# Extension of the TensorEngine warm-up ahead of the first attention layer with 32×32 tiled matmuls

A Trainium2 kernel in raw Bass, reviewed for correctness before it was run.

## The reference

~~~python
import numpy as np
import jax
import jax.numpy as jnp
def _softmax(x, axis=-1):
    return jax.nn.softmax(x, axis=axis)
def _gelu(x):
    return jax.nn.gelu(x, approximate=True)
def _silu(x):
    return jax.nn.silu(x)
def _sigmoid(x):
    return jax.nn.sigmoid(x)
def _layernorm(x, axis=-1, eps=1e-05):
    m = jnp.mean(x, axis=axis, keepdims=True)
    v = jnp.var(x, axis=axis, keepdims=True)
    return (x - m) / jnp.sqrt(v + eps)
def _scatter_add(tgt, idx, src, axis=0):
    return tgt.at[idx].add(src)
def _segment_sum(src, seg, n):
    return jax.ops.segment_sum(src, seg, n)
kernel_name = 'mk_flamingo_gated_d2_seqx_r4_644b22'
def setup_inputs(seed: int=0):
    np.random.seed(seed)
    _w = jnp.asarray
    def _rec_inputs():
        import jax
        import jax.numpy as jnp
        _rk = jax.random.key(seed)
        x = -0.0002928 + 1 * jax.random.normal(jax.random.fold_in(_rk, 1), (8, 256, 256), jnp.float32)
        _lenS = 256 - jax.random.randint(jax.random.fold_in(_rk, 7), (8,), 0, max(1, 256 // 4) + 1, jnp.int32)
        _lenS2 = 77 - jax.random.randint(jax.random.fold_in(_rk, 8), (8,), 0, max(1, 77 // 4) + 1, jnp.int32)
        _ctx_1024P = jax.random.normal(jax.random.fold_in(_rk, 11), (8, 16, 256), jnp.float32)
        _ctx_1024c = jax.random.dirichlet(jax.random.fold_in(_rk, 511), 0.3 * jnp.ones((16,), jnp.float32), (8, 77))
        _ctx_1024t = jnp.einsum('bsk,bkd->bsd', _ctx_1024c, _ctx_1024P)
        _ctx_1024t = _ctx_1024t * jax.lax.rsqrt(jnp.mean(jnp.square(_ctx_1024t)) + 1e-12) * 0.953939
        ctx_1024 = 4.13588e-05 + 0.999923 * (_ctx_1024t + 0.3 * jax.random.normal(jax.random.fold_in(_rk, 611), (8, 77, 256), jnp.float32))
        _g = jax.random.normal(jax.random.fold_in(_rk, 9001), (2, 2), jnp.float32)
        _g = jnp.sign(_g) * jnp.maximum(jnp.abs(_g), 1.0) + (_g == 0) * 1.0
        g_xattn = _g[0]
        g_ffn = _g[1]
        return (x, ctx_1024, g_xattn, g_ffn)
    x, ctx_1024, g_xattn, g_ffn = _rec_inputs()
    def _L0_xattn_setup():
        import jax, jax.numpy as jnp
        import numpy as np
        HIDDEN = 256
        NUM_HEADS = 16
        HEAD_DIM = HIDDEN // NUM_HEADS
        key = jax.random.key(seed)
        k1, k2, k3, k4, k5, k6 = jax.random.split(key, 6)
        B, SQ, SKV = (4, 256, 512)
        s = HIDDEN ** (-0.5)
        return {'xq': jax.random.normal(k1, (B, SQ, HIDDEN), jnp.float32), 'xkv': jax.random.normal(k2, (B, SKV, HIDDEN), jnp.float32), 'Wq': jax.random.normal(k3, (HIDDEN, HIDDEN), jnp.float32) * s, 'Wkv': jax.random.normal(k4, (2 * HIDDEN, HIDDEN), jnp.float32) * s, 'Wout': jax.random.normal(k5, (HIDDEN, HIDDEN), jnp.float32) * s, 'bout': jax.random.normal(k6, (HIDDEN,), jnp.float32) * 0.01}
    _L0_xattn_all = _L0_xattn_setup()
    _L0_xattn_in = {k: v for k, v in _L0_xattn_all.items() if k in ('Wq', 'Wkv', 'Wout', 'bout')}
    del _L0_xattn_all
    def _L0_ffn_setup():
        import jax, jax.numpy as jnp
        import numpy as np
        D_MODEL = 256
        D_FF = 704
        N_EXPERTS = 8
        key = jax.random.key(seed)
        k_in, k1, k2, k3 = jax.random.split(key, 4)
        scale = 0.02
        inputs = jax.random.normal(k_in, (4, N_EXPERTS * 512, D_MODEL), dtype=jnp.float32)
        w1 = jax.random.normal(k1, (N_EXPERTS, D_MODEL, D_FF), dtype=jnp.float32) * scale
        w3 = jax.random.normal(k3, (N_EXPERTS, D_MODEL, D_FF), dtype=jnp.float32) * scale
        w2 = jax.random.normal(k2, (N_EXPERTS, D_FF, D_MODEL), dtype=jnp.float32) * scale
        return {'inputs': inputs, 'w1': w1, 'w3': w3, 'w2': w2}
    _L0_ffn_all = _L0_ffn_setup()
    _L0_ffn_in = {k: v for k, v in _L0_ffn_all.items() if k in ('w1', 'w3', 'w2')}
    del _L0_ffn_all
    def _L1_xattn_setup():
        import jax, jax.numpy as jnp
        import numpy as np
        import math
        D_MODEL = 256
        NUM_HEADS = 16
        D_K = D_MODEL // NUM_HEADS
        def _split_heads(x):
            B, S, D = x.shape
            return x.reshape(B, S, NUM_HEADS, D_K).transpose(0, 2, 1, 3)
        key = jax.random.key(seed)
        ks = jax.random.split(key, 11)
        B, S, D = (2, 512, D_MODEL)
        scale = 1.0 / math.sqrt(D)
        inp = {'Q': jax.random.normal(ks[0], (B, S, D), jnp.float32), 'K': jax.random.normal(ks[1], (B, S, D), jnp.float32), 'V': jax.random.normal(ks[2], (B, S, D), jnp.float32), 'W_q': jax.random.normal(ks[3], (D, D), jnp.float32) * scale, 'b_q': jax.random.normal(ks[4], (D,), jnp.float32) * scale, 'W_k': jax.random.normal(ks[5], (D, D), jnp.float32) * scale, 'b_k': jax.random.normal(ks[6], (D,), jnp.float32) * scale, 'W_v': jax.random.normal(ks[7], (D, D), jnp.float32) * scale, 'b_v': jax.random.normal(ks[8], (D,), jnp.float32) * scale, 'W_o': jax.random.normal(ks[9], (D, D), jnp.float32) * scale, 'b_o': jax.random.normal(ks[10], (D,), jnp.float32) * scale}
        return inp
    _L1_xattn_all = _L1_xattn_setup()
    _L1_xattn_in = {k: v for k, v in _L1_xattn_all.items() if k in ('W_q', 'b_q', 'W_k', 'b_k', 'W_v', 'b_v', 'W_o', 'b_o')}
    del _L1_xattn_all
    def _L1_ffn_setup():
        import jax, jax.numpy as jnp
        import numpy as np
        import math
        D_MODEL = 256
        D_FF = 1024
        NUM_EXPERTS = 8
        NUM_SHARED = 1
        E_ROUTED = NUM_EXPERTS - NUM_SHARED
        TOP_K = 2
        CAP_FACTOR = 1.25
        B, S = (4, 512)
        T = B * S
        CAPACITY = math.ceil(CAP_FACTOR * T * TOP_K / E_ROUTED)
        SHARED_SCALE = 1.0
        def _layernorm(x, g, b, eps=1e-05):
            mu = jnp.mean(x, axis=-1, keepdims=True)
            var = jnp.mean((x - mu) ** 2, axis=-1, keepdims=True)
            return (x - mu) * jax.lax.rsqrt(var + eps) * g + b
        key = jax.random.key(seed)
        ks = jax.random.split(key, 10)
        s = 0.02
        return {'x': jax.random.normal(ks[0], (B, S, D_MODEL), dtype=jnp.float32), 'ln_g': jnp.ones((D_MODEL,), jnp.float32), 'ln_b': jnp.zeros((D_MODEL,), jnp.float32), 'Wr': jax.random.normal(ks[1], (D_MODEL, E_ROUTED), jnp.float32) * s, 'W1': jax.random.normal(ks[2], (E_ROUTED, D_MODEL, D_FF), jnp.float32) * s, 'W3': jax.random.normal(ks[3], (E_ROUTED, D_MODEL, D_FF), jnp.float32) * s, 'W2': jax.random.normal(ks[4], (E_ROUTED, D_FF, D_MODEL), jnp.float32) * s, 'W1s': jax.random.normal(ks[5], (D_MODEL, D_FF), jnp.float32) * s, 'W3s': jax.random.normal(ks[6], (D_MODEL, D_FF), jnp.float32) * s, 'W2s': jax.random.normal(ks[7], (D_FF, D_MODEL), jnp.float32) * s}
    _L1_ffn_all = _L1_ffn_setup()
    _L1_ffn_in = {k: v for k, v in _L1_ffn_all.items() if k in ('ln_g', 'ln_b', 'Wr', 'W1', 'W3', 'W2', 'W1s', 'W3s', 'W2s')}
    del _L1_ffn_all
    return {'x': x, 'ctx_1024': ctx_1024, 'g_xattn': g_xattn, 'g_ffn': g_ffn, 'L0_xattn_Wq': _L0_xattn_in['Wq'], 'L0_xattn_Wkv': _L0_xattn_in['Wkv'], 'L0_xattn_Wout': _L0_xattn_in['Wout'], 'L0_xattn_bout': _L0_xattn_in['bout'], 'L0_ffn_w1': _L0_ffn_in['w1'], 'L0_ffn_w3': _L0_ffn_in['w3'], 'L0_ffn_w2': _L0_ffn_in['w2'], 'L1_xattn_W_q': _L1_xattn_in['W_q'], 'L1_xattn_b_q': _L1_xattn_in['b_q'], 'L1_xattn_W_k': _L1_xattn_in['W_k'], 'L1_xattn_b_k': _L1_xattn_in['b_k'], 'L1_xattn_W_v': _L1_xattn_in['W_v'], 'L1_xattn_b_v': _L1_xattn_in['b_v'], 'L1_xattn_W_o': _L1_xattn_in['W_o'], 'L1_xattn_b_o': _L1_xattn_in['b_o'], 'L1_ffn_ln_g': _L1_ffn_in['ln_g'], 'L1_ffn_ln_b': _L1_ffn_in['ln_b'], 'L1_ffn_Wr': _L1_ffn_in['Wr'], 'L1_ffn_W1': _L1_ffn_in['W1'], 'L1_ffn_W3': _L1_ffn_in['W3'], 'L1_ffn_W2': _L1_ffn_in['W2'], 'L1_ffn_W1s': _L1_ffn_in['W1s'], 'L1_ffn_W3s': _L1_ffn_in['W3s'], 'L1_ffn_W2s': _L1_ffn_in['W2s']}
def reference(x, ctx_1024, g_xattn, g_ffn, L0_xattn_Wq, L0_xattn_Wkv, L0_xattn_Wout, L0_xattn_bout, L0_ffn_w1, L0_ffn_w3, L0_ffn_w2, L1_xattn_W_q, L1_xattn_b_q, L1_xattn_W_k, L1_xattn_b_k, L1_xattn_W_v, L1_xattn_b_v, L1_xattn_W_o, L1_xattn_b_o, L1_ffn_ln_g, L1_ffn_ln_b, L1_ffn_Wr, L1_ffn_W1, L1_ffn_W3, L1_ffn_W2, L1_ffn_W1s, L1_ffn_W3s, L1_ffn_W2s):
    import jax
    import jax.numpy as jnp
    def _L0_xattn_ref(xq, xkv, Wq, Wkv, Wout, bout):
        import jax, jax.numpy as jnp
        import numpy as np
        HIDDEN = 256
        NUM_HEADS = 16
        HEAD_DIM = HIDDEN // NUM_HEADS
        B, SQ, H = xq.shape
        SKV = xkv.shape[1]
        scale = HEAD_DIM ** (-0.5)
        q = (xq @ Wq.T).reshape(B, SQ, NUM_HEADS, HEAD_DIM)
        kv = (xkv @ Wkv.T).reshape(B, SKV, 2, NUM_HEADS, HEAD_DIM)
        k, v = (kv[:, :, 0], kv[:, :, 1])
        att = jax.nn.softmax(jnp.einsum('bxhd,byhd->bhxy', q, k) * scale, axis=-1)
        x = jnp.einsum('bhxy,byhd->bxhd', att, v).reshape(B, SQ, H)
        return x @ Wout.T + bout
    def _L0_ffn_ref(inputs, w1, w3, w2):
        import jax, jax.numpy as jnp
        import numpy as np
        D_MODEL = 256
        D_FF = 704
        N_EXPERTS = 8
        B, T, D = inputs.shape
        E = w1.shape[0]
        C = T // E
        x = inputs.reshape(B, E, C, D)
        gate = jnp.einsum('becd,edf->becf', x, w1)
        up = jnp.einsum('becd,edf->becf', x, w3)
        h = jax.nn.silu(gate) * up
        out = jnp.einsum('becf,efd->becd', h, w2)
        return out.reshape(B, T, D)
    def _L1_xattn_ref(Q, K, V, W_q, b_q, W_k, b_k, W_v, b_v, W_o, b_o):
        import jax, jax.numpy as jnp
        import numpy as np
        import math
        D_MODEL = 256
        NUM_HEADS = 16
        D_K = D_MODEL // NUM_HEADS
        def _split_heads(x):
            B, S, D = x.shape
            return x.reshape(B, S, NUM_HEADS, D_K).transpose(0, 2, 1, 3)
        q = _split_heads(Q @ W_q.T + b_q)
        k = _split_heads(K @ W_k.T + b_k)
        v = _split_heads(V @ W_v.T + b_v)
        scores = jnp.einsum('bhqd,bhkd->bhqk', q, k) / jnp.sqrt(jnp.float32(D_K))
        probs = jax.nn.softmax(scores, axis=-1)
        out = jnp.einsum('bhqk,bhkd->bhqd', probs, v)
        B, H, S, dk = out.shape
        out = out.transpose(0, 2, 1, 3).reshape(B, S, H * dk)
        return out @ W_o.T + b_o
    def _L1_ffn_ref(x, ln_g, ln_b, Wr, W1, W3, W2, W1s, W3s, W2s):
        import jax, jax.numpy as jnp
        import numpy as np
        import math
        D_MODEL = 256
        D_FF = 1024
        NUM_EXPERTS = 8
        NUM_SHARED = 1
        E_ROUTED = NUM_EXPERTS - NUM_SHARED
        TOP_K = 2
        CAP_FACTOR = 1.25
        B, S = (4, 512)
        T = B * S
        CAPACITY = math.ceil(CAP_FACTOR * T * TOP_K / E_ROUTED)
        SHARED_SCALE = 1.0
        def _layernorm(x, g, b, eps=1e-05):
            mu = jnp.mean(x, axis=-1, keepdims=True)
            var = jnp.mean((x - mu) ** 2, axis=-1, keepdims=True)
            return (x - mu) * jax.lax.rsqrt(var + eps) * g + b
        Bx, Sx, D = x.shape
        Tn = Bx * Sx
        h = _layernorm(x, ln_g, ln_b).reshape(Tn, D)
        logits = h @ Wr
        top_vals, top_idx = jax.lax.top_k(logits, TOP_K)
        gates = jax.nn.softmax(top_vals, axis=-1)
        idx = top_idx.T.reshape(-1)
        gat = gates.T.reshape(-1)
        tok = jnp.tile(jnp.arange(Tn), TOP_K)
        onehot = jax.nn.one_hot(idx, E_ROUTED, dtype=jnp.int32)
        pos = jnp.sum(jnp.cumsum(onehot, axis=0) * onehot, axis=-1) - 1
        keep = pos < CAPACITY
        pos_c = jnp.where(keep, pos, CAPACITY)
        xe = jnp.zeros((E_ROUTED, CAPACITY, D), h.dtype).at[idx, pos_c].set(h[tok], mode='drop')
        a = jnp.einsum('ecd,edf->ecf', xe, W1)
        b = jnp.einsum('ecd,edf->ecf', xe, W3)
        ye = jnp.einsum('ecf,efd->ecd', jax.nn.silu(a) * b, W2)
        out_slots = ye[jnp.clip(idx, 0, E_ROUTED - 1), jnp.clip(pos_c, 0, CAPACITY - 1)]
        out_slots = out_slots * (gat * keep.astype(gat.dtype))[:, None]
        routed = jnp.zeros((Tn, D), h.dtype).at[tok].add(out_slots)
        shared = jax.nn.silu(h @ W1s) * (h @ W3s) @ W2s
        out = routed + SHARED_SCALE * shared
        return out.reshape(Bx, Sx, D)
    x = x + jnp.tanh(g_xattn[0]) * _L0_xattn_ref(_layernorm(x, axis=-1), ctx_1024, L0_xattn_Wq, L0_xattn_Wkv, L0_xattn_Wout, L0_xattn_bout)
    x = x + jnp.tanh(g_ffn[0]) * _L0_ffn_ref(_layernorm(x, axis=-1), L0_ffn_w1, L0_ffn_w3, L0_ffn_w2)
    x = x + jnp.tanh(g_xattn[1]) * _L1_xattn_ref(_layernorm(x, axis=-1), ctx_1024, ctx_1024, L1_xattn_W_q, L1_xattn_b_q, L1_xattn_W_k, L1_xattn_b_k, L1_xattn_W_v, L1_xattn_b_v, L1_xattn_W_o, L1_xattn_b_o)
    x = x + jnp.tanh(g_ffn[1]) * _L1_ffn_ref(_layernorm(x, axis=-1), L1_ffn_ln_g, L1_ffn_ln_b, L1_ffn_Wr, L1_ffn_W1, L1_ffn_W3, L1_ffn_W2, L1_ffn_W1s, L1_ffn_W3s, L1_ffn_W2s)
    return x
_drawn_inputs = setup_inputs
def setup_inputs(seed=0):
    import zlib
    import numpy as np
    out = dict(_drawn_inputs(seed))
    spreads = {'g_ffn': (-1.0, 0.6), 'L1_ffn_ln_g': (1.0, 0.6), 'L1_ffn_ln_b': (0.0, 0.8)}
    factors = {'L0_xattn_bout': 8.0,
     'L0_ffn_w1': 3.151,
     'L0_ffn_w3': 3.123,
     'L0_ffn_w2': 3.11,
     'L1_xattn_b_q': 4.65,
     'L1_xattn_b_k': 8.0,
     'L1_ffn_Wr': 3.819,
     'L1_ffn_W1': 3.352,
     'L1_ffn_W3': 3.322,
     'L1_ffn_W2': 3.318}
    for name, (base, spread) in spreads.items():
        noise = np.random.default_rng([zlib.crc32(name.encode()), seed]).standard_normal(out[name].shape)
        drawn = base * np.exp(spread * noise) if base else spread * noise
        out[name] = jnp.asarray(drawn.astype(out[name].dtype))
    for name, factor in factors.items():
        out[name] = (out[name] * factor).astype(out[name].dtype)
    return out
~~~

## The kernel before

This version passed the check below.

Parts that the change does not touch are left out, as marked.

~~~python
from contextlib import ExitStack
import numpy as np
import concourse.bass as bass
from concourse import mybir
ALU = mybir.AluOpType
ACT = mybir.ActivationFunctionType
F32 = mybir.dt.float32
F32R = mybir.dt.float32r
I32 = mybir.dt.int32
AX_X = mybir.AxisListType.X
P = 128
B, S, D = 8, 256, 256
KT = D // P
HALVES = S // P
T = B * HALVES
KV, H, HD = 77, 16, 16
HT = H // KT
SC = KV * HT
PT = -(-SC // P)
KP = PT * P // HT
ROW_TILES = 4
HG = HT // ROW_TILES
KC = KV * HG
VW = P + HT
HALF_KEYS = B * KV // 2
WARM = 9
VT = -(-B * KV // P)
V_GROUPS = (((0,), (1, 2), (3, 4)), ((4,), (0, 1), (2, 3)))
# ... lines 29 to 32 left out
FT = F1 // P
SLOTS = E1 * CAP
ROW = D + 1
XE_ROWS = 6144
NOWHERE = 8192
TT, TR = 6, CAP // 6
TR_EVEN = TR // 16 * 16
HC = CAP // 2
EPS = 1e-5
PIECE = 512
Q, K, V, O = range(4)
def flamingo_program(nc, x, ctx_t, attn_w, rows, cols, gates, router_w, w_first, w_second, xe, ye, v_d, out):
    with ExitStack() as scope:
        def sem(name):
            return scope.enter_context(nc.semaphore(name))
        def psum(name, shape):
            return scope.enter_context(nc.psum_tensor(name, shape, F32))
# ... lines 50 to 55 left out
        xe = nc.dram_tensor("slot_rows", [XE_ROWS, ROW], F32, kind="Internal").ap()
# ... lines 57 to 62 left out
        yh = sb("yh", [P, T, ROW])
        ident = sb("ident", [P, P])
        before = sb("before", [P, P])
        ones = sb("ones", [P, P])
        earlier = sb("earlier", [P, 2, E1, T])
        head_mask = sb("head_mask", [P, HT])
# ... lines 69 to 165 left out
        bank_p = [psum(f"bank_p{i}", [P, 512]) for i in range(2)]
        banks = [bank[0][:], bank[1][:], score[0][:, 0:512], score[0][:, 512:], score[1][:, 0:512], score[1][:, 512:],
                 bank_p[0][:], bank_p[1][:]]
        last_banks = (bank_p[0], bank_p[1], bank[0], bank[1])
# ... lines 170 to 215 left out
        HID_FREE = 2
# ... lines 217 to 219 left out
        SHARED_CHUNKS = B * S // PIECE
        EARLY = SHARED_CHUNKS - 1
        GU_SHARED = 0
        GU_ROUTED = GU_SHARED + FT * EARLY
        GU_LATE = GU_ROUTED + 2 * FT * E1
        STREAM = E1 + 2
        YR_FREE = 2
        assert XE_ROWS * ROW % (P * B) == 0 and XE_ROWS * ROW // P // B <= T * ROW and XE_ROWS >= (E1 + 1) * CAP
        def mm3(o, a_hi, a_lo, b_hi, b_lo, start, stop):
            nc.tensor.matmul(o, a_hi, b_hi, start=start, stop=False)
            nc.tensor.matmul(o, a_hi, b_lo, start=False, stop=False)
            return nc.tensor.matmul(o, a_lo, b_hi, start=False, stop=stop)
        def piece13_slot_load(x1, f):
            return E0 + (2 * x1 if f < 4 else x1) + 1
# ... lines 234 to 263 left out
        def _(sp):
# ... lines 265 to 394 left out
            with sp.Fori(0, E1 - 1) as e:
                expert_loads(e, True)
            expert_loads(E1 - 1, False)
            sp.wait_ge(xet_psum, 4 * (E1 + 1))
            sp.wait_ge(home_ready, E1 + 1)
            sp.wait_ge(y_stored, 16 * TT * E1)
            ye_rows = ye[0:2 * T * P, :].rearrange("(k t p) d -> p k t d", k=2, p=P)
            for q in range(4):
                for k in range(2):
                    sp.dma_start(yg4(k, q), ye_rows[:, k, 4 * q:4 * q + 4, :]).then_inc(gathered[q], 16)
            for c in range(3):
                sp.wait_ge(final, 4 * c + 4)
                sp.dma_start(out[:, 4 * c:4 * c + 4, :], xs[:, 4 * c:4 * c + 4, :]).then_inc(stored, 16)
            sp.wait_ge(ys_done, T - 1)
            sp.dma_start(out[:, T - 4:T - 1, :], xs[:, T - 4:T - 1, :]).then_inc(stored, 16)
            sp.wait_ge(ys_done, T)
            sp.dma_start(out[:, T - 1:, :], xs[:, T - 1:, :]).then_inc(stored, 16)
            sp.wait_ge(stored, 5 * 16)
        @block.tensor
        def _(pe):
            def transpose4(o, src):
                for kt in range(KT):
                    for h in range(HALVES):
                        last = nc.tensor.transpose(o[:, kt * S + h * P:kt * S + (h + 1) * P],
                                                   src[:, h, kt * P:(kt + 1) * P], ident[:])
                return last
            def keys(dt, half, o):
                for kt in range(KT):
                    last = nc.tensor.matmul(o, wa[:, kt, K, dt * P:(dt + 1) * P],
                                            ctx_all[:, kt, half * HALF_KEYS:(half + 1) * HALF_KEYS], start=kt == 0, stop=kt == KT - 1)
                return last
            def key_bank(dt, half):
                return score[dt][:, half * 512:half * 512 + HALF_KEYS]
            def norm_t(g):
                pe.wait_ge(xn_ready, g + 1)
                if isinstance(g, int) and g == 0:
                    pe.wait_ge(masked, 2)
                transpose4(bank[0], xn).then_inc(xnt_psum, 1)
            def norm2_t(g):
                pe.wait_ge(xn2_ready, g + 1)
                transpose4(bank[0], xn2).then_inc(xn2t_psum, 1)
            def route_logits(g, o):
                pe.wait_ge(stage_ready, staged(1, g))
                for h in range(HALVES):
                    for kt in range(KT):
                        last = nc.tensor.matmul(o[:, h * 8:h * 8 + 8], stage[:, kt, h * P:(h + 1) * P], rw[:, kt, :],
                                                start=kt == 0, stop=kt == KT - 1)
                last.then_inc(logit_psum, 1)
            def scores(g, par, u, first):
                dt, qt = unit(g, u)
                if u == 2 or u == 0 and not first:
                    pe.wait_ge(sub_done, 4 * g + u)
                for hg in range(ROW_TILES):
                    rows = slice(hg * HG * HD, (hg + 1) * HG * HD)
                    last = nc.tensor.matmul(score_tiles(u)[:, hg, :], q_t[rows, par, dt, qt * P:(qt + 1) * P],
                                            kb[rows, par, dt, :], start=True, stop=True)
                last.then_inc(s_psum, 1)
            def prob_transposes(g, u):
                pe.wait_ge(exp_done, 4 * g + u + 1)
                if not (isinstance(g, int) and g == 0 and u == 0):
                    pe.wait_ge(pt_ready, 8 * g + 2 * u)
                for grp, tiles in enumerate(((0, 1, 2), (3, 4))):
                    for i, j in enumerate(tiles):
                        last = nc.tensor.transpose(bank_p[grp][:, i * P:(i + 1) * P], prob[u][:, j * P:(j + 1) * P], ident[:])
                    last.then_inc(pt_psum, 1)
            def weighted_values(g, dt):
                pe.wait_ge(pt_ready, 8 * g + 4 * dt + (6 if isinstance(g, int) and g == B and dt == 0 else 4))
                pe.wait_ge(v_in[dt], 16 * HT * (g + 1))
                for qt in range(HALVES):
                    for j in range(PT):
                        last = nc.tensor.matmul(bank[1][:, qt * VW:(qt + 1) * VW], prob_t[:, dt * PT + j, qt * P:(qt + 1) * P],
                                                v_blk[:, dt * PT + j, :], start=j == 0, stop=j == PT - 1)
                last.then_inc(pv_psum, 1)
            def out_transposes(g):
                pe.wait_ge(oq_ready, KT * g + KT)
                transpose4(bank[0], o_q).then_inc(ot_psum, 1)
            def project_out(g, o):
                pe.wait_ge(ot_ready, g + 1)
                for qt in range(HALVES):
                    for dt in range(KT):
                        last = nc.tensor.matmul(o[:, qt * D:(qt + 1) * D], o_t[:, dt, qt * P:(qt + 1) * P],
                                                wa[:, dt, O, :], start=dt == 0, stop=dt == KT - 1)
                last.then_inc(o_psum, 1)
            def queries(g):
                pe.wait_ge(xnt_ready, g + 1)
                for dt in range(KT):
                    for kt in range(KT):
                        last = nc.tensor.matmul(bank[0][:, dt * S:(dt + 1) * S], wa[:, kt, Q, dt * P:(dt + 1) * P],
                                                xn_t[:, kt, :], start=kt == 0, stop=kt == KT - 1)
                last.then_inc(q_psum, 1)
            def values(layer, i, o):
                for c, t in enumerate(V_GROUPS[layer][i]):
                    for kt in range(KT):
                        last = nc.tensor.matmul(o[0:v_tile_rows(t), c * D:(c + 1) * D], ctx_all[:, kt, t * P:t * P + v_tile_rows(t)],
                                                wa[:, kt, V, :], start=kt == 0, stop=kt == KT - 1)
                last.then_inc(v_psum, 1)
            def attention_step(layer, b, n, par):
                g = b + B * layer
                start = layer == 0 and n == 0
                some = n != 0
                two = n is None or n >= 2
                three = n is None or n >= 3
                final_step = n == B - 1
                pe.wait_ge(qt_ready, KT * g + KT)
                pe.wait_ge(kb_ready, g + 1)
                if not (layer == 1 and n == 0):
                    scores(g, par, 0, start)
                    scores(g, par, 1, start)
                if three:
                    norm2_t(g - 3)
                if some:
                    prob_transposes(g - 1, 2)
                if two:
                    if three:
                        pe.wait_ge(stage_ready, staged(layer, g - 3))
                    out_transposes(g - 2)
                if layer == 1 and three:
                    route_logits(g - 3, bank[1][:, HALVES * VW:])
                if some:
                    if layer == 0 and n == 1:
                        pe.wait_ge(v_ready, 3)
                    weighted_values(g - 1, 0)
                if some:
                    prob_transposes(g - 1, 3)
                if start:
                    pe.wait_ge(wv_in, 16)
                    values(0, 0, bank[1])
                if two:
                    pe.wait_ge(ot_ready, g - 1)
                if not final_step:
                    norm_t(g + 1)
                if start:
                    pe.wait_ge(v_ready, 1)
                    values(0, 1, bank[1])
                if n == 0:
                    queries(g + 1)
                if start:
                    pe.wait_ge(kt_ready, 1)
                if layer == 0 and n == 1:
                    pe.wait_ge(wa_in, 16)
                if some:
                    pe.wait_ge(oq_ready, KT * g - 1)
                if layer == 1 and three:
                    pe.wait_ge(logit_done, b - 2)
                if two:
                    project_out(g - 2, bank[1])
                scores(g, par, 2, start)
                scores(g, par, 3, start)
                if layer == 1 and n == 0:
                    pe.wait_ge(y0_done, 1)
                    pe.wait_ge(y0_late, 2)
                prob_transposes(g, 0)
                if some and not final_step:
                    queries(g + 1)
                if final_step:
                    pe.wait_ge(x_new, g - 1)
                    weighted_values(g - 1, 1)
                prob_transposes(g, 1)
                if start:
                    pe.wait_ge(v_ready, 2)
                    values(0, 2, bank[1])
                if some and not final_step:
                    if two:
                        pe.wait_ge(x_new, g - 1)
                    weighted_values(g - 1, 1)
                if final_step:
                    out_transposes(g - 1)
            def warm_array():
                pe.wait_ge(consts, 1)
                for _ in range(WARM):
                    nc.tensor.matmul(bank_p[0][:, 0:P], ones[:], ones[:], start=True, stop=True)
            def attention(layer):
                if layer == 0:
                    warm_array()
                    pe.wait_ge(wk_in, 16)
                    pe.wait_ge(ctx_all_in[0], 16)
                    keys(0, 0, key_bank(0, 0))
                    keys(1, 0, key_bank(1, 0)).then_inc(k_first, 1)
                    norm_t(0)
                    pe.wait_ge(wq_in, 16)
                    queries(0)
                    pe.wait_ge(ctx_all_in[1], 16)
                    keys(0, 1, bank_p[0][:, 0:HALF_KEYS])
                    keys(1, 1, bank_p[1][:, 0:HALF_KEYS]).then_inc(k_psum, 1)
                else:
                    pe.wait_ge(half_qt, KT)
                    pe.wait_ge(kb_ready, B + 1)
                    scores(B, 0, 0, False)
                    scores(B, 0, 1, False)
                    pe.wait_ge(xn_ready, B + 1)
                    half_norm_t(1).then_inc(xnt_psum, 1)
                    pe.wait_ge(xnt_ready, B + 1)
                    half_queries(1).then_inc(q_psum, 1)
                    pe.wait_ge(wa_in, 32)
                for n in range(3):
                    attention_step(layer, n, n, n % 2)
                with pe.Fori(0, 2) as pair:
                    attention_step(layer, 2 * pair + 3, None, 1)
                    attention_step(layer, 2 * pair + 4, None, 0)
                attention_step(layer, B - 1, B - 1, 1)
                g = B * layer + B - 1
                prob_transposes(g, 2)
                pe.wait_ge(oq_ready, KT * g)
                weighted_values(g, 0)
                if layer == 1:
                    pe.wait_ge(sub_done, 4 * g + 4)
                    shared_weights(0)
                    pe.wait_ge(lo_ready, B + PIECE // S)
                    pe.wait_ge(hi_ready, B + PIECE // S)
                    shared_gate_up(0, 0)
                prob_transposes(g, 3)
                if layer == 0:
                    project_out(g - 1, banks[4])
                    pe.wait_ge(wv_in, 32)
                    values(1, 0, banks[5])
                pe.wait_ge(ot_ready, g)
                norm2_t(g - 2)
                pe.wait_ge(oq_ready, KT * g + 1)
                weighted_values(g, 1)
                if layer == 0:
                    pe.wait_ge(wk_in, 32)
                    keys(0, 0, key_bank(0, 0))
                    pe.wait_ge(stage_ready, staged(layer, g - 2))
                else:
                    route_logits(g - 2, bank[0])
                    project_out(g - 1, bank_p[0])
                    shared_gate_up(0, 1)
                    pe.wait_ge(logit_done, B - 2)
                out_transposes(g)
                if layer == 0:
                    keys(0, 1, key_bank(0, 1))
                project_out(g, bank[1])
                norm2_t(g - 1)
                if layer == 0:
                    values(1, 1, bank_p[0])
                    pe.wait_ge(x_new, g)
                    pe.wait_ge(v_ready, 4)
                    keys(1, 0, key_bank(1, 0))
                    keys(1, 1, key_bank(1, 1)).then_inc(k_psum, 1)
                else:
                    shared_gate_up(0, 2)
                    route_logits(g - 1, bank[0])
                    shared_gate_up(0, 3)
                    pe.wait_ge(logit_done, B - 1)
                pe.wait_ge(stage_ready, staged(layer, g - 1))
                norm2_t(g)
                if layer == 0:
                    values(1, 2, bank_p[1])
                else:
                    route_logits(g, bank[0])
            def first_gate_up(e, m):
                pe.wait_ge(hi13, M0 * e + m + 1)
                pe.wait_ge(lo13, M0 * e + m + 1)
                pe.wait_ge(hid0_ready, M0 * e + m + 1)
                for gu in range(1 if m == 0 else 2):
                    for kt in range(KT):
                        c = kt * (P if m == 0 else 2 * P) + gu * P
                        rhs = [a[:, kt, :].rearrange("p (b s) -> p b s", s=S)[:, :, bass.ds(e * C0, C0)] for a in (act_hi, act_lo)]
                        last = mm3(banks[m][:, gu * S:(gu + 1) * S], w_hi[:, m, c:c + P], w_lo[:, m, c:c + P],
                                   rhs[0], rhs[1], kt == 0, kt == KT - 1)
                last.then_inc(gu0_psum, 1)
            def first_down(e, par):
                pe.wait_ge(y0_kept, 2 * e + 2)
                for k in range(M0):
                    j, c = k // 2, k % 2 * D
                    w = M0 + 3 * par + j
                    pe.wait_ge(hid0_ready, M0 * (e + 1) + k + 1)
                    if k % 2 == 0:
                        pe.wait_ge(hi2, 3 * e + j + 1)
                        if j == 0:
                            pe.wait_ge(lo2, e + 1)
                        else:
                            pe.wait_ge(lo2_first, 2 * e + j)
                    for h in range(HALVES):
                        last = mm3(bank_p[h][:, 0:D], hid0_hi[par][:, k, h * P:(h + 1) * P], hid0_lo[par][:, k, h * P:(h + 1) * P],
                                   w_hi[:, w, c:c + D], w_lo[:, w, c:c + D], k == 0, k == M0 - 1)
                last.then_inc(y0_psum, 1)
            def last_first_down():
                e, par = E0 - 1, 1
                pe.wait_ge(y0_kept, 2 * e + 2)
                for h in range(HALVES):
                    for k in range(M0):
                        j, c = k // 2, k % 2 * D
                        w = M0 + 3 * par + j
                        if h == 0:
                            pe.wait_ge(hid0_ready, M0 * (e + 1) + k + 1)
                        if h == 0 and k % 2 == 0:
                            pe.wait_ge(hi2, 3 * e + j + 1)
                            if j == 0:
                                pe.wait_ge(lo2, e + 1)
                            else:
                                pe.wait_ge(lo2_first, 2 * e + j)
                        last = mm3(bank_p[h][:, 0:D], hid0_hi[par][:, k, h * P:(h + 1) * P], hid0_lo[par][:, k, h * P:(h + 1) * P],
                                   w_hi[:, w, c:c + D], w_lo[:, w, c:c + D], k == 0, k == M0 - 1)
                    last.then_inc((y0_first, y0_psum)[h], 1)
            def half_norm_t(h):
                for kt in range(KT):
                    last = nc.tensor.transpose(bank[0][:, kt * S + h * P:kt * S + (h + 1) * P], xn2[:, h, kt * P:(kt + 1) * P], ident[:])
                return last
            def half_queries(h):
                for dt in range(KT):
                    for kt in range(KT):
                        last = nc.tensor.matmul(bank[1][:, dt * S + h * P:dt * S + (h + 1) * P], wa[:, kt, Q, dt * P:(dt + 1) * P],
                                                stage[:, kt, h * P:(h + 1) * P], start=kt == 0, stop=kt == KT - 1)
                return last
            def first_layer(e, par, before_it):
                for m in range(M0):
                    first_gate_up(e, m)
                    if m == 1 and before_it:
                        first_down(e - 1, 1 - par)
                    if isinstance(e, int) and e == E0 - 1 and m == 4:
                        pe.wait_ge(hid0_ready, M0 * E0 + 2)
                        pe.wait_ge(half_xn, 1)
                        half_norm_t(0).then_inc(half_xnt_psum, 1)
            def gate_up(n, f, width, rhs_hi, rhs_lo):
                for gu in range(2):
                    for kt in range(KT):
                        c = kt * 2 * P + gu * P
                        last = mm3(banks[2 + 2 * (f % 2) + gu][:, 0:width], w_hi[:, f, c:c + P], w_lo[:, f, c:c + P],
                                   rhs_hi[kt], rhs_lo[kt], kt == 0, kt == KT - 1)
                last.then_inc(gu_psum, 1)
            def down(o, at, width, n=None):
                for f in range(FT):
                    j, c = FT + f // 2, f % 2 * D
                    if n is not None:
                        pe.wait_ge(hid_ready, hid_count(n + f))
                    last = mm3(o, hid_hi[:, f, at:at + width], hid_lo[:, f, at:at + width], w_hi[:, j, c:c + D], w_lo[:, j, c:c + D],
                               f == 0, f == FT - 1)
                return last
            def shared_base(c):
                return FT * c + GU_SHARED if not isinstance(c, int) or c < EARLY else GU_LATE + FT * (c - EARLY)
            def shared_gate_up(c, f):
                n = shared_base(c) + f
                pe.wait_ge(gu_free, n + 2)
                gate_up(n, f, PIECE, *([a[:, kt, bass.ds(c * PIECE, PIECE)] for kt in range(KT)] for a in (act_hi, act_lo)))
            def shared_down(c, j):
                if not isinstance(c, int) or 4 * c + j >= 2:
                    pe.wait_ge(ys_done, 4 * c + j - 1)
                down(bank_p[j % 2][:, 0:D], j * P, P, shared_base(c) if j == 0 else None).then_inc(ys_psum, 1)
            def last_down(j):
                if j == 0:
                    pe.wait_ge(yr_copied, YR_FREE + TT * E1)
# ... lines 737 to 755 left out
            def slots_t(e, hf):
                pe.wait_ge(xe_load, 32 * (e + 1))
                for kt in range(KT):
# ... lines 759 to 761 left out
                    for j in range(3):
                        last = nc.tensor.transpose(bank[kt][:, j * TR:(j + 1) * TR],
                                                   xe_in[:, 3 * hf + j, kt * P:(kt + 1) * P], ident[0:TR, 0:TR])
                    last.then_inc(xet_psum, 1)
            def expert(e):
# ... lines 767 to 790 left out
            with pe.Fori(0, E0 // 2 - 1) as pair:
                first_layer(2 * pair + 1, 1, True)
                first_layer(2 * pair + 2, 0, True)
            first_layer(E0 - 1, 1, True)
            pe.wait_ge(wq_in, 32)
            pe.wait_ge(half_xnt, 1)
# ... lines 797 to 799 left out
            TE = T * E1
# ... lines 801 to 805 left out
            for c in range(2):
                last = nc.tensor.matmul(bank[1][0:TE, c * P:(c + 1) * P], pick_v[:, c * TE:(c + 1) * TE], ones[:], start=True, stop=True)
            last.then_inc(sums_psum, 1)
            shared_gate_up(0, FT - 1)
            pe.wait_ge(sums_kept, 1)
            pe.wait_ge(earlier_done, 4)
            nc.tensor.matmul(bank[0][:, 0:2 * TE], before[:], pick_v, start=True, stop=False)
            nc.tensor.matmul(bank[0][:, TE:2 * TE], tile_sums[0:TE, 1, :], earlier_v[0:TE, 0:TE], start=False, stop=False)
            nc.tensor.matmul(bank[0][:, 0:2 * TE], tile_sums[0:TE, 0, :], earlier_v[0:TE, :], start=False, stop=True).then_inc(pos_psum, 1)
            shared_down_weights(0)
            for j in range(4):
# ... lines 817 to 829 left out
        def _(act):
# ... lines 831 to 961 left out
            def attention(layer):
# ... lines 963 to 993 left out
                if layer == 0:
                    values(1, 0, banks[5])
                norm2_t(g - 2, False)
                high(layer, g - 2, B - 3)
# ... lines 998 to 1020 left out
            def first_silu(e, m):
# ... lines 1022 to 1024 left out
                act.wait_ge(prod0_done, n + 1)
                nc.scalar.activation(silu0[0:rows_n, m % 4, :], banks[m][0:rows_n, 0:S], ACT.Silu).then_inc(silu0_done, 1)
            def first_high(e, par, m):
                act.wait_ge(prod0_done, M0 * e + m + 5)
                up = banks[m][64:P, 0:S] if m == 0 else banks[m][:, S:2 * S]
                nc.scalar.activation(hid0_hi[par][0:64 if m == 0 else P, m, :], up, ACT.Copy).then_inc(hid0_high, 1)
            def first_layer(e, par, before_it):
# ... lines 1032 to 1062 left out
            def shared_silu(c, f):
                base = GU_SHARED + FT * c if c < EARLY else GU_LATE + FT * (c - EARLY)
                silu_of(base + f, f % 2, banks[2 + 2 * (f % 2)], P, PIECE)
            def hidden_high(n, f, at, width):
                act.wait_ge(gu_free, n + 4)
# ... lines 1068 to 1080 left out
            def expert(e):
                for hf in range(2):
                    for f in range(FT):
                        n = GU_ROUTED + 2 * FT * e + FT * hf + f
                        silu_of(n, f % 2, banks[2 + 2 * (f % 2)][:, 0:HC], P, HC)
                        if hf > 0 or f > 0:
                            g = (f - 1) % FT
# ... lines 1088 to 1108 left out
            first_layer(0, 0, False)
            first_layer(1, 1, True)
            first_layer(2, 0, True)
            with act.Fori(1, E0 // 2 - 1) as pair:
                first_layer(2 * pair + 1, 1, True)
                first_layer(2 * pair + 2, 0, True)
            first_layer(E0 - 1, 1, True)
            last_outputs()
            attention(1)
# ... lines 1118 to 1133 left out
        def _(dve):
# ... lines 1135 to 1191 left out
            def max_sub(g, u, start):
# ... lines 1193 to 1199 left out
                nc.vector.tensor_tensor(by_tile(prob[u]), score_tiles(u).rearrange("p g (n h) -> p g n h", h=HG),
                                        of.unsqueeze(2).to_broadcast([P, ROW_TILES, KV, HG]), ALU.subtract).then_inc(sub_done, 1)
            def normalise_out(g, dt):
                dve.wait_ge(pv_psum, KT * g + dt + 1)
# ... lines 1204 to 1206 left out
                nc.vector.tensor_tensor(o_q[:, :, dt * P:(dt + 1) * P].rearrange("p q (h d) -> p q h d", d=HD),
                                        pv[:, :, 0:P].rearrange("p q (h d) -> p q h d", d=HD),
                                        recip[:].unsqueeze(3).to_broadcast([P, HALVES, HT, HD]), ALU.mult).then_inc(oq_ready, 1)
            def add_attention(layer, b, g, o):
                dve.wait_ge(o_psum, g + 1)
# ... lines 1212 to 1266 left out
            def select_heads():
                dve.wait_ge(masked, 1)
                nc.vector.tensor_reduce(head_sel[:], ident[:].rearrange("p (n h) -> p h n", h=HT), AX_X, ALU.add).then_inc(sel_done, 1)
                dve.wait_ge(sel_done, 1)
            def clear_probs():
                for p in prob:
                    nc.vector.memset(p[:, SC:], 0.0)
            def clear_values():
                nc.vector.tensor_copy(v_blk[:, :, P:], head_sel[:].unsqueeze(1).to_broadcast([P, KT * PT, HT]))
                nc.vector.memset(v_blk[:, :, 0:P], 0.0).then_inc(v_zero, 1)
            def attention(layer):
                if layer == 0:
                    norm_stats(0, 0, True)
                    norm(0, 0, True)
                    norm_stats(0, 1, False)
                    select_heads()
# ... lines 1283 to 1318 left out
                if layer == 0:
                    add_attention(layer, B - 2, g - 1, banks[4])
                    norm2_stats(B - 2, g - 1, False)
                    normalise_out(g, 1)
# ... lines 1323 to 1371 left out
            def first_product(e, m):
                rows_n = 64 if m == 0 else P
                up = banks[m][64:P, 0:S] if m == 0 else banks[m][:, S:2 * S]
                dve.wait_ge(silu0_done, M0 * e + m + 1)
                nc.vector.tensor_tensor(up, silu0[0:rows_n, m % 4, :], up, ALU.mult).then_inc(prod0_done, 1)
            def first_low(e, par, m):
                rows_n = 64 if m == 0 else P
                up = banks[m][64:P, 0:S] if m == 0 else banks[m][:, S:2 * S]
                dve.wait_ge(hid0_high, M0 * e + m + 1)
                nc.vector.tensor_tensor(hid0_lo[par][0:rows_n, m, :], up, hid0_hi[par][0:rows_n, m, :].bitcast(F32),
# ... lines 1382 to 1427 left out
            def shared_hidden(c, f):
                n = (GU_SHARED + FT * c if c < EARLY else GU_LATE + FT * (c - EARLY)) + f
                up = banks[2 + 2 * (f % 2) + 1]
                product(n, f % 2, up, P, PIECE)
                if c == 0:
# ... lines 1433 to 1461 left out
            def expert(e):
                for hf in range(2):
                    for f in range(FT):
                        n = GU_ROUTED + 2 * FT * e + FT * hf + f
                        product(n, f % 2, banks[2 + 2 * (f % 2) + 1][:, 0:HC], P, HC)
                        if hf > 0 or f > 0:
                            g, at = (f - 1) % FT, HC * (hf if f > 0 else 0)
# ... lines 1469 to 1481 left out
            def routing_choices():
# ... lines 1483 to 1489 left out
                wide = [P, T, E1]
                w_bc = order_w[:].unsqueeze(1).to_broadcast(wide)
                for c in range(2):
                    src = lv if c == 0 else cand[:]
                    step(nc.vector.tensor_reduce(top[:, c, :], src, AX_X, ALU.max))
                    step(nc.vector.tensor_tensor(eq[:], src, top[:, c, :].unsqueeze(2).to_broadcast(wide), ALU.is_equal))
                    step(nc.vector.tensor_tensor(eq[:], eq[:], w_bc, ALU.mult))
                    step(nc.vector.tensor_reduce(best[:], eq[:], AX_X, ALU.max))
                    by_token = pick[:, c].rearrange("p e t -> p t e")
                    picked = nc.vector.tensor_tensor(by_token, w_bc, best[:].unsqueeze(2).to_broadcast(wide), ALU.is_equal)
                    if c == 1:
                        picked.then_inc(route, 1)
# ... lines 1502 to 1512 left out
            def routing_first(steps):
                dve.wait_ge(route, 1)
                for c in range(2):
                    last = nc.vector.tensor_tensor(part[:, c], pick[:, c], base_e[:].unsqueeze(2).to_broadcast([P, E1, T]), ALU.mult)
                slot_step(steps, last)
                slot_step(steps, of_choice(first, part))
# ... lines 1519 to 1545 left out
            for e in range(1, E0 - 1):
                first_layer(e, e % 2, True)
            first_layer(E0 - 1, 1, True)
            attention(1)
            routing_choices()
# ... lines 1551 to 1588 left out
        def _(pool):
# ... lines 1590 to 1596 left out
            def add_out_bias(layer, b):
# ... lines 1598 to 1602 left out
                two = xs[:, bass.ds(b * HALVES, HALVES), :]
                nc.gpsimd.tensor_tensor(two, two, row[:, layer, :].unsqueeze(1).to_broadcast([P, HALVES, D]), ALU.add).then_inc(xb_done, 1)
            def add_first_layer(b):
                two = xs[:, bass.ds(b * HALVES, HALVES), :]
                nc.gpsimd.tensor_tensor(two, two, yh[:, bass.ds(b * HALVES, HALVES), 0:D], ALU.add).then_inc(x_ffn, 1)
            def keys_blocked(b, g):
# ... lines 1609 to 1611 left out
                for dt in range(KT):
                    last = nc.gpsimd.tensor_tensor(
                        kb[:, b % 2, dt, :].rearrange("p (n h) -> p n h", h=HG),
                        k_t[:, dt, bass.ds(b * KV, KV)].unsqueeze(2).to_broadcast([P, KV, HG]),
                        pair_mask[:].unsqueeze(1).to_broadcast([P, KV, HG]), ALU.mult)
                last.then_inc(kb_ready, 1)
            def act_low(b, g):
# ... lines 1619 to 1714 left out
            def first_layer(e, par):
                pool.wait_ge(hi2, 3 * e + 1)
                low(M0, M0 + 3 * par).then_inc(lo2, 1)
                for m in range(M0):
                    low13(M0 * (e + 1) + m, m, m)
                    if isinstance(e, int) and e == E0 - 2 and m == 2:
                        half_rstd_of(0, half_mv, half_eps, half_rstd, 1)
            for t in (ident, before, ones):
                nc.gpsimd.memset(t[:], 1.0)
            nc.gpsimd.memset(head_mask[:], float(HD) ** -0.5)
# ... lines 1725 to 1730 left out
            pool.wait_ge(consts, 1)
            nc.gpsimd.affine_select(out=ident[:], in_=ident[:], pattern=[[-1, P]], compare_op=ALU.is_equal, fill=0.0,
                                    base=0, channel_multiplier=1).then_inc(masked, 1)
            nc.gpsimd.affine_select(out=before[:], in_=before[:], pattern=[[1, P]], compare_op=ALU.is_gt, fill=0.0,
# ... lines 1735 to 1800 left out
def kernel(**inputs):
# ... lines 1802 to 1845 left out
    ins = [nc.dram_tensor(k, v.shape, F32, kind="ExternalInput").ap() for k, v in arrays.items()]
    xe = nc.dram_tensor("slots_in", [SLOTS, D], F32, kind="Internal").ap()
    ye = nc.dram_tensor("slots_out", [SLOTS, D], F32, kind="Internal").ap()
    out = nc.dram_tensor("out_d", [P, T, D], F32, kind="ExternalOutput").ap()
    v_d = nc.dram_tensor("values", [2 * B, KP, D], F32, kind="Internal").ap()
# ... lines 1851 to 1854 left out
~~~

## The change

The change lengthens the warm-up that keeps the PE array busy while the first weights and context arrive. After the nine full-array matmuls on `ones`, it issues sixteen 32×32-tiled matmuls. They cover every pairing of row group and column group, with a 256-column moving operand built from `ident`. The target bank rotates with `(c - i) % 4`, so no two tiles of the round write the same bank and quadrant. The results are throwaway: real work later overwrites each bank with `start=True`.

~~~diff
--- before.py
+++ after.py
@@ -562,8 +562,11 @@
             def warm_array():
                 pe.wait_ge(consts, 1)
                 for _ in range(WARM):
                     nc.tensor.matmul(bank_p[0][:, 0:P], ones[:], ones[:], start=True, stop=True)
+                for c in range(4):
+                    for i in range(4):
+                        nc.tensor.matmul(banks[(0, 1, 6, 7)[(c - i) % 4]][c * 32:c * 32 + 32, 0:256], ones[i * 32:i * 32 + 32, 0:32], ident[i * 32:i * 32 + 32, 0:128].unsqueeze(1).to_broadcast([32, 2, 128]), start=True, stop=True)
             def attention(layer):
                 if layer == 0:
                     warm_array()
                     pe.wait_ge(wk_in, 16)
~~~

## The check

The check is the build for the chip, then a run in the instruction-level simulator with its race detector on. The run must end, and the outputs must be finite and agree with the reference within bounds. The ways it can end:

A. it passes
B. a data race: two accesses to the same memory (SBUF, PSUM or DRAM) that nothing orders, a PSUM bank conflict among them
C. a semaphore race: a wait that different increments can meet, or an increment or clear that is not ordered with a wait and can change what the wait sees
D. deadlock or hang: instructions wait on each other for ever, whether the build finds the cycle, the simulator stops, or the run times out
E. NaN or inf turns up in an output or on the way
F. wrong values: finite, but they differ from the reference by more than the check allows
G. a read of memory that was never written or still holds another tile's data, or an access out of bounds
H. the build refuses the kernel: no space, an operand or instruction that the hardware rules do not allow, or a check of the builder such as low-precision accumulation
I. the chip stops the program with an error

## The review, before the run

The new code is sixteen matmuls in `warm_array`, run once on PE before `wk_in`. Each reads `ones` and `ident` from SBUF and writes 32 partitions × 256 columns of banks 0, 1, 6 or 7.

**`ident` (least trusted).** Pool writes it twice. The first write is `nc.gpsimd.memset(t[:], 1.0)` in the loop over `(ident, before, ones)`. The second comes after `pool.wait_ge(consts, 1)`: `nc.gpsimd.affine_select(out=ident[:], in_=ident[:], ...).then_inc(masked, 1)`, which rewrites the tile in place to form the identity.

The only wait on PE before the new reads is `pe.wait_ge(consts, 1)` at the top of `warm_array`. That is the same threshold that releases Pool into the in-place rewrite. Once `consts` reaches 1, Pool may write `ident` while PE reads `ident[i * 32:i * 32 + 32, 0:128]`. Over i = 0..3 the reads cover all 128 rows and all 128 columns, so the overlap is the whole tile.

No edge orders the two in either direction. PE signals nothing that Pool awaits before the select, and PE does not wait for `masked`.

The other readers of `ident` show the rule. `norm_t` has `pe.wait_ge(masked, 2)` for g = 0, and `select_heads` has `dve.wait_ge(masked, 1)`. In `attention(0)`, `norm_t(0)` runs only after `warm_array` and the first `keys`, so its wait is too late.

The nine earlier matmuls do not close this. They read only `ones`, which the shown code never rewrites after its memset. They take time on PE, perhaps enough for the select to finish, but elapsed time is not an ordering. The Trainium skill's "Trainium Architecture — The Big Picture" says engines run in parallel and synchronize only through semaphores. A detector that follows semaphores must report this read against this write.

**PSUM among the tiles.** Slot (c, i) goes to bank `(0, 1, 6, 7)[(c - i) % 4]`, quadrant c. For fixed c, the four i values give four different banks. For a fixed bank, the four c values give four different quadrants. All sixteen bank × quadrant pairs are distinct. This satisfies the rule in the skill's "PSUM — Partial Sum Buffer" that different row tiles must not write one bank × quadrant at once.

**PSUM before and after.** The nine full-array matmuls write `bank_p[0]`, which is bank 6. They use every row group and precede the tiles on the same engine. The first later shown writers of these banks are `norm_t(0)` and `queries(0)` on `bank[0]`, `values` on `bank[1]`, and `keys` on `bank_p`. All are PE instructions that start fresh groups. Other engines read these banks only after PE increments that come later, so nothing uses the throwaway results.

**Shapes.** The stationary operand is [32, 32], the moving operand is [32, 2, 128] with a zero step, and the output is [32, 256]. A three-dimensional moving operand into a flat 256-column output already occurs in `first_gate_up`. The output takes 1 KiB, within one bank.

**Tile positions.** `scores` already starts operands at partitions 0, 32, 64 and 96. An output starting at partition 96 has no precedent in the shown code, but the skill's "TensorE: Matmul & The Clock Gate" lists 0/32/64/96 as legal on both sides. A small build risk remains.

**Semaphores.** The change adds no increment or wait, so every count stays as it was. No new deadlock or semaphore race appears.

**Uninitialised reads and numerics.** `ones` and `ident` have both been memset by the time `consts` fires, assuming the omitted increment follows those memsets. Either state of `ident` is finite, with values 0 or 1. The outputs are discarded, so wrong values or NaN cannot follow from this. The harmless data does not remove the unordered access.

Chances: A 5%, B 87%, C 1%, D 1%, E 0.5%, F 0.5%, G 1%, H 3.5%, I 0.5%.

Forecast: B.

## The result

The version failed with a data race.

~~~text
RaceCondition: Single-core race (core 0)
READ(ident_56) without proper synchronization with prior op WRITE(ident_56) which is Pool instruction #27, but this READ is only synchronized with Pool instructions through #25.
Prior Instruction I-7447 :  PL TensorScalarAffineSelect wait:S[consts]>=1 out=[dt.float32@ident_56_set:[[128, 128], [1, 128]]] in=[R[Pool_zero], dt.float32@ident_56_set:[[128, 128], [1, 128]]] base=0 pattern=[[-1, 128]] channel_multiplier=1 compare_op=AluOpType.is_equal fill_value=nan  update:S[masked]++1
Current Instruction I-890 :  PE Matmult out=[dt.float32@bank0_set:[[512, 32], [1, 256]]] in=[dt.float32@ident_56_set:[[128, 32], [0, 2], [1, 128]], dt.float32@ones_58_set:[[128, 32], [1, 32]]] start_tensor_calc=True stop_tensor_calc=True tile_size=(32, 32) tile_position=(0, 0) 
~~~

## The repair

A later version passed the same check. Against the failing version:

~~~diff
--- before.py
+++ after.py
@@ -559,19 +559,19 @@
                     weighted_values(g - 1, 1)
                 if final_step:
                     out_transposes(g - 1)
             def warm_array():
                 pe.wait_ge(consts, 1)
                 for _ in range(WARM):
                     nc.tensor.matmul(bank_p[0][:, 0:P], ones[:], ones[:], start=True, stop=True)
                 for c in range(4):
                     for i in range(4):
-                        nc.tensor.matmul(banks[(0, 1, 6, 7)[(c - i) % 4]][c * 32:c * 32 + 32, 0:256], ones[i * 32:i * 32 + 32, 0:32], ident[i * 32:i * 32 + 32, 0:128].unsqueeze(1).to_broadcast([32, 2, 128]), start=True, stop=True)
+                        nc.tensor.matmul(banks[(0, 1, 6, 7)[(c - i) % 4]][c * 32:c * 32 + 32, 0:256], ones[i * 32:i * 32 + 32, 0:32], ones[i * 32:i * 32 + 32, 0:128].unsqueeze(1).to_broadcast([32, 2, 128]), start=True, stop=True)
             def attention(layer):
                 if layer == 0:
                     warm_array()
                     pe.wait_ge(wk_in, 16)
                     pe.wait_ge(ctx_all_in[0], 16)
                     keys(0, 0, key_bank(0, 0))
                     keys(1, 0, key_bank(1, 0)).then_inc(k_first, 1)
                     norm_t(0)
                     pe.wait_ge(wq_in, 16)
~~~

## Why

**The fault.** The added matmuls take `ident[i * 32:i * 32 + 32, 0:128]` as their moving operand. In the shown code Pool writes `ident` twice. First it is filled with 1.0 by `nc.gpsimd.memset(t[:], 1.0)` in the loop over `(ident, before, ones)`. Then, after `pool.wait_ge(consts, 1)`, the first `affine_select` rewrites the same tile in place and ends with `.then_inc(masked, 1)`.

PE enters `warm_array` through `pe.wait_ge(consts, 1)`. Nothing later in that function waits for Pool. The one semaphore value that lets PE reach its reads is therefore also the value that lets Pool start the rewrite. The select announces its end on `masked`, and PE first waits for `masked` in `norm_t(0)`, which comes after `warm_array` and the first `keys`.

**The message.** The prior operation is Pool instruction #27, a `TensorScalarAffineSelect` with `wait:S[consts]>=1` and `update:S[masked]++1`. That is the in-place select on `ident`. The read is ordered with Pool instructions "through #25" only, so #27 lies beyond what PE knows to be finished.

The reader is a `Matmult` with `tile_position=(0, 0)` and an output in `bank0_set`. Row position 0 means i = 0, column position 0 means c = 0, and `(c - i) % 4` is then 0, which selects `banks[0]`, that is `bank[0]`. The report is on the first of the sixteen new matmuls. Its input `[[128, 32], [0, 2], [1, 128]]` is the broadcast slice of `ident`.

The nine matmuls before it read only `ones`. They delay the read, but no semaphore passes from the select to PE, and the detector judges by semaphores.

**The repair.** One line changes. The moving operand becomes `ones[i * 32:i * 32 + 32, 0:128]`, with the same shape and broadcast. `ones` is a memset target like `ident`, and no shown line writes it again. PE already read it behind the same `consts` wait in the version that passed. With the change, the sixteen matmuls touch no memory that a shown Pool line rewrites after `consts`.

This is a cure and not a silencing, because the conflicting access is gone. The values fed to the array change from identity rows to ones. That has no bearing on the result, since the products are discarded.

The loops, the bank rotation, the 32-partition outputs and the 32×32 stationary slices of `ones` are the same in the failing and the passing version. They had nothing to do with the fault.

Another cure would be `pe.wait_ge(masked, 1)` before the sixteen matmuls, the threshold DVE uses in `select_heads` (not run). It would keep the identity data but make the warm-up wait for the select.

**Not settled.** The message carries one report, so it does not show whether the other fifteen reads would have been reported too. By the code they have the same missing edge. The line that raises `consts` is left out, so which Pool instruction #25 is cannot be named. The message prints `fill_value=nan` where the code says `fill=0.0`. It also lists a `Pool_zero` register among the inputs, and nothing shown explains the printed value.

## On a chip

By the code, the missing order exists on a chip as well: PE could read `ident` before, during or after the rewrite. The harm would stay in throwaway products, because PE only reads `ident` and the shown later work on these banks starts fresh; the passing repair writes the same banks with other data. This rests on the code; no chip run is shown.

## The review in hindsight

The review named the cause and chose the right letter. The deciding step was to compare the two waits: "That is the same threshold that releases Pool into the in-place rewrite." It then checked what other readers of `ident` wait for, `masked` in `norm_t` and in `select_heads`, and noted that the one in `norm_t(0)` comes too late for `warm_array`.

It also refused to count the nine earlier matmuls as protection: "elapsed time is not an ordering." The message bears this out, since the read was synchronized only through Pool #25 while the select was #27.

Its separate PSUM count found all sixteen bank × quadrant pairs distinct. The repair kept that layout and passed, so the small build risk it left open for an output at partition 96 did not come about either.

## What to carry to other kernels

When a change adds a reader of a constant tile, list every write to that tile, including in-place rewrites after the first fill, and find the semaphore that the last one raises. A wait that covers the memset does not cover a later `affine_select` that the same semaphore value releases. Earlier instructions on the reading engine that wait on nothing the last write leads to add time but no order. For throwaway work whose data does not matter, read a tile that is already final at the wait in place.
